# A change to a kernel

A Trainium2 kernel in raw Bass. Each change is traced through the code before it is run; then its result is given, and at the end why.

## The inputs

From the reference program:

~~~python
kernel_name = 'mk_metaformer_d4_conv_nhwc256_r4_3f35fd'
~~~

The reference program's inputs, by name, type and shape:

~~~text
x: float32 [4, 32, 32, 64]
L0_conv_W_in: float32 [256, 64]
L0_conv_conv_w: float32 [128, 1, 4]
L0_conv_conv_b: float32 [128]
L0_conv_W_out: float32 [64, 128]
L0_ffn_Wg: float32 [64, 8]
L0_ffn_bg: float32 [8]
L0_ffn_W1: float32 [8, 64, 256]
L0_ffn_b1: float32 [8, 256]
L0_ffn_W2: float32 [8, 256, 64]
L0_ffn_b2: float32 [8, 64]
L1_conv_rhs: float32 [3, 3, 64, 64]
L1_ffn_Wr: float32 [64, 8]
L1_ffn_br: float32 [8]
L1_ffn_W1: float32 [8, 64, 128]
L1_ffn_b1: float32 [8, 128]
L1_ffn_W2: float32 [8, 128, 64]
L1_ffn_b2: float32 [8, 64]
L1_ffn_gamma: float32 [64]
L1_ffn_beta: float32 [64]
L2_conv_w1: float32 [64, 4]
L2_conv_b1: float32 [4]
L2_conv_w2: float32 [4, 64]
L2_conv_b2: float32 [64]
L2_ffn_W_gat: float32 [64, 16]
L2_ffn_att_src: float32 [4, 4]
L2_ffn_att_dst: float32 [4, 4]
L2_ffn_b_gat: float32 [16]
L2_ffn_ln_gamma: float32 [16]
L2_ffn_ln_beta: float32 [16]
L2_ffn_W1: float32 [4, 64, 128]
L2_ffn_b1: float32 [4, 128]
L2_ffn_W2: float32 [4, 128, 64]
L2_ffn_b2: float32 [4, 64]
L2_ffn_edge_index: int32 [2, 262144]
L3_conv_h: float32 [8]
L3_ffn_router_w: float32 [8, 64]
L3_ffn_w1: float32 [8, 682, 64]
L3_ffn_w2: float32 [8, 64, 682]
L3_ffn_w3: float32 [8, 682, 64]
~~~

## The kernel

This version passes the check below. Parts that the changes do not touch are left out, as marked.

~~~python
from contextlib import ExitStack
import concourse.bass as bass
from concourse import mybir
F32 = mybir.dt.float32
BF16 = mybir.dt.bfloat16
F16 = mybir.dt.float16
I32 = mybir.dt.int32
U32 = mybir.dt.uint32
ALU = mybir.AluOpType
ACT = mybir.ActivationFunctionType
AX = mybir.AxisListType
RMAX = bass.bass_isa.ReduceOp.max
P = 128
B, H, W, C = 4, 32, 32, 64
NT = W
GT = 4
# ... lines 17 to 22 left out
XW = (NT + TAPS - 1) * P
# ... lines 24 to 26 left out
L3F = (8, 114, 6)
MOES = [L0F, L1F, L2F, L3F]
# ... lines 29 to 38 left out
EPP = N_EDGES // P
TOP = 8
SEG = 256
NSEG = EPP // SEG
SEG_ROUNDS = 11
SEG_KEPT = SEG_ROUNDS * TOP
SEG_NEAR = 32
NEAR_LIST = NSEG * SEG_NEAR
FAR_LIST = NSEG * SEG_KEPT
GONE = -1.0e9
FAR_LEAST = -float(NODES * SEG)
BLK = TOP
NBLK = EPP // BLK
LIST_BLOCKS = 20
LISTED = LIST_BLOCKS * BLK
WIN = 16
LIST_SHORT, LIST_LONG = 112, 162
LOWEST = [min(W - WIN, max(0, round(16 * (max(0.0, 1 - (c + 0.5) / LIST_SHORT) + max(0.0, 1 - (c + 0.5) / LIST_LONG)) - 9.5)))
          for c in range(LISTED)]
GATHERS = 4
HOTS = 3
FQ = 64
FARB = 16
FAR_SIDE = 2
FAR_STEPS = FAR_LIST // FARB
assert FAR_LIST % FARB == 0
SRCW = 2 * HEADS + HEADS * HK
DSTW = 2 * HEADS
MSG = HEADS * HK + HEADS
PAD = W + 2
CAPACITY = -(-NODES * 5 // (4 * 8))
QMAX = 127.0
ROUND = 1.5 * 2.0 ** 23
# ... lines 72 to 90 stand in the diff
    def __call__(self, ins):
        ins.then_inc(self.sem, 1)
        self.at += 1
        self.eng.wait_ge(self.sem, self.at if self.i is None else self.i * self.per + self.at)
    def enter(self, i, per):
        self.i, self.per, self.first = i, per, self.at
    def leave(self, times):
        assert self.at - self.first == self.per, (self.at - self.first, self.per)
        self.at = self.first + times * self.per
        self.i = None
def settle(eng, sem):
    eng.sem_inc(sem, 1)
def far_steps(k):
    return range(FAR_STEPS * k // LIST_BLOCKS, FAR_STEPS * (k + 1) // LIST_BLOCKS)
def run_rest(eng, flag, block):
    with eng.If(flag > 0):
        with eng.Fori(0, NBLK) as b:
            block(b)
def build_program(nc, a, out):
    ctx = ExitStack()
    def sb(name, shape, dt=F32):
        return ctx.enter_context(nc.sbuf_tensor(name, shape, dt))
    def sem(name):
        return ctx.enter_context(nc.semaphore(name))
    with ctx:
        X = sb("X", [P, NT, C])
        XC = sb("XC", [P, NT, C])
        Y = sb("Y", [P, NT, C])
        SQ = sb("SQ", [P, NT, C])
        ACC = sb("ACC", [P, NT, C])
        yT = sb("yT", [P, NT * P], F16)
        yg = sb("yg", [P, 2, GT, 2, C], F16)
        ygf = sb("ygf", [P, 2, GT, C])
# ... lines 124 to 130 left out
        identh = sb("identh", [P, P], F16)
        ones = sb("ones", [P, P])
        blk32 = sb("blk32", [P, B])
        iotaP = sb("iotaP", [P, P])
        iotaW = sb("iotaW", [P, W])
# ... lines 136 to 147 left out
        w0in = sb("w0in", [P, 2, 2 * DI], F16)
# ... lines 149 to 152 left out
        gwp = {m: sb(f"gwp{m}", [P, 2, n], F16) for m, n in ((0, 8), (2, 16), (3, 8))}
        gb = [sb(f"gb{m}", [P, 16]) for m in range(4)]
        up = [sb(f"up{m}", [P, 2, e * f * k], F16) for m, (e, k, f) in enumerate(MOES[:3])]
# ... lines 156 to 174 left out
        rcp = sb("rcp", [P, 2, C], F16)
        rh = sb("rh", [P, P])
        before = sb("before", [P, P])
# ... lines 178 to 180 left out
        pick_to = sb("pick_to", [P, SUBS], I32)
        pick_from = sb("pick_from", [P, SUBS], I32)
        tile_expert = sb("tile_expert", [1, TILES], I32)
        pick_gates = sb("pick_gates", [P, PICKS, NT])
        twoid = sb("twoid", [P, C])
        lastsel = sb("lastsel", [P, P])
        halfsel = sb("halfsel", [P, 2, P])
        zerob = sb("zerob", [P, P], BF16)
        iotaQ = sb("iotaQ", [P, FQ, FARB // FAR_SIDE], BF16)
        farkeys = sb("farkeys", [P, EPP])
        farsorted = sb("farsorted", [P, FAR_LIST])
        farhi = sb("farhi", [P, FAR_LIST], BF16)
        farlo = sb("farlo", [P, FAR_LIST], BF16)
        counted = sb("counted", [P, SEG])
        lowest = sb("lowest", [P, LISTED])
        segint = segsrc[:].bitcast(I32)
        over = sb("over", [P, 4])
        counts = sb("counts", [P, 2, 2])
        plan = sb("plan", [P, 4], I32)
        fardst = sb("fardst", [P, NT])
        esrc = ACC[:].rearrange("p t c -> p (t c)").bitcast(I32)
        edst = Y[:].rearrange("p t c -> p (t c)").bitcast(I32)
        farhot = Y[:].rearrange("p t c -> p (t c)").bitcast(BF16).rearrange("p (s k d q c) -> p s k d q c", s=2, k=2, d=FAR_SIDE, q=FQ)
        farcnt = Y[:].rearrange("p t c -> p (t c)")[:, 0:FQ]
        farkeys_int = SQ[:].rearrange("p t c -> p (t c)")[:, 0:2 * FAR_LIST].bitcast(I32).rearrange("p (k n) -> p k n", k=2)
        xbuf = arena[:, 0:XW]
        zs = arena[:, XW:XW + NT * P]
        spread = arena[:, 0:2 * BLK * WIN * MSG].rearrange("p (s c w m) -> p s c w m", s=2, c=BLK, w=WIN)
        spread_all = arena[:, 0:BLK * W * MSG].rearrange("p (c w m) -> p c w m", c=BLK, w=W)
        onehot = arena[:, 5120:5120 + HOTS * BLK * P].rearrange("p (s c q) -> p s c q", s=HOTS, c=BLK)
        hotT = arena[:, 8192:8192 + 2 * BLK * P].rearrange("p (s c q) -> p s c q", s=2, c=BLK)
        ew = arena[:, 10240:10240 + BLK * WIN * 2 * HEADS].rearrange("p (c w k) -> p c w k", c=BLK, w=WIN)
        ee = arena[:, 11264:11264 + BLK * WIN * HEADS].rearrange("p (c w h) -> p c w h", c=BLK, w=WIN)
        raw3 = arena[:, 4096:4096 + 2 * RAW3].rearrange("p (s n) -> p s n", s=2)
        cut3 = arena[:, 4096 + 2 * RAW3:4096 + 2 * RAW3 + ROW3].bitcast(F16).rearrange("p (s n) -> p s n", s=2)
        arena_at = [0]
        def in_arena(n):
# ... lines 218 to 227 stand in the diff
        cum = [yTf[:, 256 * n:256 * (n + 1)].rearrange("p (t e) -> p t e", t=NT) for n in (1, 2)]
        slots = yTf[:, 768:1024].rearrange("p (t e) -> p t e", t=NT)
        pick_slot = yTf[:, 1024:1088].rearrange("p (k t) -> p k t", k=PICKS)
        slot_no = yTf[:, 1088:1152].bitcast(I32)
        slot_part = yTf[:, 1152:1216].bitcast(I32)
        slot_high, slot_low = (yTf[:, 1216 + 32 * k:1248 + 32 * k].bitcast(BF16) for k in range(2))
        n_of = yTf[:, 1280:1288]
        tiles_no = yTf[:, 1288:1296].bitcast(I32)
        tiles_of = yTf[:, 1296:1304]
        first_tile = yTf[:, 1304:1312]
# ... lines 238 to 246 stand in the diff
        nearlist = sil[:].rearrange("p a n -> p (a n)")[:, 512:512 + NEAR_LIST]
        shortlist = sil[:].rearrange("p a n -> p (a n)")[:, 832:832 + LISTED]
        nodes = sil[:].rearrange("p a n -> p (a n)")[:, 0:LISTED].bitcast(I32)
        places = sil[:].rearrange("p a n -> p (a n)")[:, LISTED:2 * LISTED]
        within = sil[:].rearrange("p a n -> p (a n)")[:, 2 * LISTED:3 * LISTED]
        hid = keys[:, 0:4 * GN].rearrange("p (s n) -> p s n", s=4)
        hidp = hS[:].rearrange("p a n -> p (a n)").bitcast(F16).rearrange("p (a k n) -> p a k n", a=12, k=2)
        stage_up, at = [], XW + NT * P
        for e, k, f in MOES[:3]:
            stage_up.append(arena[:, at:at + e * k * f])
            at += e * k * f
        assert at <= 12288
        sil_flat = sil[:].rearrange("p a n -> p (a n)")
        stage_w0 = sil_flat[:, 0:2 * DI]
        stage_gw = {m: sil_flat[:, o:o + n] for m, o, n in ((0, 256, 8), (2, 264, 16), (3, 280, 8))}
        cu = hS[:, 0:2, :]
        csu = hS[:, 2:4, :]
        cy = hS[:, 4:6, :]
        picked_hid = [hS[:, k, :] for k in range(4)]
        picked_up = hS[:, 4:6, :].rearrange("p a n -> p (a n)").bitcast(F16).rearrange("p (u k n) -> p u k n", u=B * PICKS, k=2)
        picked_dn = hS[:, 6, :].rearrange("p (u c) -> p u c", u=B * PICKS)
        picked_ub = hS[:, 7, 0:B * PICKS]
        picked_b2 = hS[0:C, 7, 16:16 + B]
        picked_g = hS[0:8, 7, 32:32 + B]
        pick_rows = hS[:, 7, 64:128].rearrange("p (k b e) -> p k b e", k=2, b=B)
        pick_all = hS[:, 7, 128:192].rearrange("p (k b e) -> p k b e", k=2, b=B)
        pick_tmp = hS[:, 7, 192:256].rearrange("p (k b e) -> p k b e", k=2, b=B)
        pick_mask = hS[:, 7, 256:264].unsqueeze(1)
        pick_at = hS[:, 7, 272:272 + B * PICKS].rearrange("p (b k) -> p b k", b=B)
        pick_gate = hS[:, 7, 288:288 + B * PICKS].rearrange("p (b k) -> p b k", b=B)
        pick_no = hS[:, 7, 304:304 + B * PICKS].bitcast(I32)
        picked_out = arena[0:C, 0:NT * P].rearrange("c (t q) -> c t q", t=NT)
# ... lines 279 to 303 left out
        ps = [ctx.enter_context(nc.psum_tensor(f"ps{n}", [P, 512], F32)) for n in range(8)]
        src_rows = nc.dram_tensor("src_rows", [NODES, SRCW], F32, kind="Internal").ap()
        dst_rows = nc.dram_tensor("dst_rows", [NODES, DSTW], F32, kind="Internal").ap()
        expert_rows = nc.dram_tensor("expert_rows", [8, P, ROW3], F16, kind="Internal").ap()
        token_rows = nc.dram_tensor("token_rows", [NODES, 2 * C], F16, kind="Internal").ap()
# ... lines 309 to 350 left out
        rows_in = [sem(f"rows_in{h}") for h in range(ROW_SLOTS)]
# ... lines 352 to 359 left out
        tile_kept = sem("tile_kept")
        tile_rows = sem("tile_rows")
        rows_cut = sem("rows_cut")
        rows_sent = [sem(f"rows_sent{h}") for h in range(2)]
# ... lines 364 to 424 left out
        def _(sp):
# ... lines 426 to 472 left out
            def load_expert(e):
                for half in range(2):
                    sp.dma_start(raw3[half * C:(half + 1) * C, e % 2, 0:UPS], a["up3"][e]).then_inc(raw_in[e % 2], 16)
                sp.dma_start(raw3[:, e % 2, UPS:RAW3], a["dn3"][e]).then_inc(raw_in[e % 2], 16)
# ... lines 477 to 501 left out
            for i in range(TILES):
# ... lines 503 to 505 left out
                sp.dma_start(expert3[:, i % 3], expert_rows[bass.ds(e, 1)].rearrange("a p n -> p (a n)")).then_inc(expert_in[i % 3], 16)
            for h in range(2):
                sp.wait_ge(rows_sent[h], 16 * SUBS // 2)
# ... lines 509 to 517 left out
        def _(v):
# ... lines 519 to 526 left out
            def bc(ap, shape):
                return ap.to_broadcast(shape)
# ... lines 529 to 630 left out
            def sort_segment(g, e):
# ... lines 632 to 644 left out
                for r in rounds:
                    at = g * SEG_KEPT + r * TOP
                    sort_round(seg[:], farsorted[:, at:at + TOP], GONE)
# ... lines 648 to 650 left out
            def cut_expert(g):
# ... lines 652 to 654 left out
                raw_dn = raw[:, UPS:RAW3].rearrange("p (f c) -> p f c", f=6)
                cut_dn = cuts3[:, 2 * UPS:ROW3].rearrange("p (f k c) -> p f k c", f=6, k=2)
                v.scalar_tensor_tensor(cuts3[:, UPS:2 * UPS], raw[:, 0:UPS], W_SCALE, cuts3[:, 0:UPS], ALU.mult, ALU.subtract).then_inc(raw_cut, 1)
                v.scalar_tensor_tensor(cut_dn[:, :, 1], raw_dn, W_SCALE, cut_dn[:, :, 0], ALU.mult, ALU.subtract).then_inc(raw_cut, 1)
            def sort_list():
# ... lines 660 to 667 left out
                t, part, there = segint[:, 0:LISTED], segdst[:, 0:LISTED].bitcast(I32), segnear[:, 0:LISTED]
                st(v.tensor_scalar(t, shortlist, -1.0, 0.0, ALU.add, ALU.max))
                st(v.tensor_scalar(nodes, t, NODES - 1, None, ALU.bitwise_and))
                st(v.tensor_scalar(part, t, 19, None, ALU.logical_shift_right))
                st(v.tensor_tensor(within, part, lowest[:], ALU.subtract))
                st(v.tensor_scalar(part, t, 12, P - 1, ALU.logical_shift_right, ALU.bitwise_and))
                st(v.tensor_scalar(places, shortlist, 0.5, 1000.0, ALU.is_lt, ALU.mult))
                st(v.tensor_tensor(places, places, part, ALU.subtract))
# ... lines 676 to 682 left out
                st(v.tensor_scalar(far_t[:, 1], far_t[:, 0], 14, None, ALU.logical_shift_right))
                st(v.tensor_copy(farhi[:], far_t[:, 1]))
                st(v.tensor_scalar(far_t[:, 1], far_t[:, 0], 8, FQ - 1, ALU.logical_shift_right, ALU.bitwise_and))
# ... lines 686 to 693 left out
            def pick_experts():
# ... lines 695 to 704 left out
                st(v.scalar_tensor_tensor(pick_tmp[:, 0], bc(iotaW[:, 0:8].unsqueeze(1), [P, B, 8]), 1.0, pick_all[:, 1],
# ... lines 706 to 733 left out
            def experts(m, T, beside=None):
                E, KH, FC = MOES[m]
# ... lines 736 to 740 left out
                    tg = T[:, g * GT:(g + 1) * GT, :]
                    v.wait_ge(bias_done, g + (ROUND0[m] + 2))
                    v.wait_ge(comb_done, g * E + (E // 2 + UNIT0[m]) + 3)
                    st(v.tensor_tensor(tg, tg, ps[7][:, 0:GT * C].rearrange("p (t c) -> p t c", t=GT), ALU.add))
                    v.sem_inc(bias_read, 1)
                def combine(g, e):
                    u = g * E + (e + UNIT0[m])
                    v.wait_ge(down_done, u + 3)
                    v.wait_ge(comb_done, u + 2)
                    for j in range(GT):
                        xt = T[:, g * GT + j, :]
                        ins = v.scalar_tensor_tensor(xt, ps[4 + e % 2][:, j * C:(j + 1) * C], gate[:, g * GT + j, e:e + 1], xt,
                                                     ALU.mult, ALU.add)
                    ins.then_inc(comb_done, 1)
                for g in range(NG):
                    stage_gates(g)
                    for e in range(E):
                        if beside:
                            beside(g, e)
                        combine(g, e)
                        if e == E // 2:
                            add_bias(g)
                v.wait_ge(comb_done, NG * E + UNIT0[m] + 2)
            def list_picks():
                answer("pe")
                total = ps[6][:, 0:NT * 8].rearrange("p (t e) -> p t e", t=NT)
                here = ps[5][:, 0:NT * 8].rearrange("p (t e) -> p t e", t=NT)
                st(v.memset(cum[0][:, 0], 0.0))
                st(v.tensor_copy(cum[0][:, 1:NT], total[:, 0:NT - 1]))
                for n in range(5):
                    a, b, d = cum[n % 2], cum[1 - n % 2], 1 << n
                    st(v.tensor_copy(b[:, 0:d], a[:, 0:d]))
                    st(v.tensor_tensor(b[:, d:NT], a[:, d:NT], a[:, 0:NT - d], ALU.add))
# ... lines 774 to 787 stand in the diff
                st(v.tensor_tensor(slots, slots, here, ALU.add))
                st(v.scalar_tensor_tensor(slots, slots, 1.0, taken, ALU.add, ALU.mult))
                st(v.tensor_reduce(pick_slot[:, 1], slots, AX.X, ALU.max))
                st(v.tensor_reduce(pick_slot[:, 0], slots, AX.X, ALU.add))
                st(v.tensor_tensor(pick_slot[:, 0], pick_slot[:, 0], pick_slot[:, 1], ALU.subtract))
                st(v.tensor_scalar(slot_no, pick_slot.rearrange("p k t -> p (k t)"), -1.0, None, ALU.add))
                st(v.tensor_scalar(slot_part, slot_no, 7, None, ALU.logical_shift_right))
                st(v.tensor_copy(slot_high, slot_part))
                st(v.tensor_scalar(slot_part, slot_no, P - 1, None, ALU.bitwise_and))
                st(v.tensor_copy(slot_low, slot_part))
                v.wait_ge(late_const, LATE_CONSTS)
                for n in range(4):
                    k, t0 = n // 2, n % 2 * (NT // 2)
                    cols = slice(n * (NT // 2), (n + 1) * (NT // 2))
                    v.tensor_tensor(low_hot[k][:, t0:t0 + NT // 2], bc(iotaB[:].unsqueeze(1), [P, NT // 2, P]),
                                    bc(slot_low[:, cols].unsqueeze(2), [P, NT // 2, P]), ALU.is_equal).then_inc(hots_made, 1)
                    shape = [P, NT // 2, SUBS]
                    st(v.tensor_tensor(high_hot[:, cols, 1], bc(iotaB[:, 0:SUBS].unsqueeze(1), shape),
                                       bc(slot_high[:, cols].unsqueeze(2), shape), ALU.is_equal))
                    v.tensor_scalar(high_hot[:, cols, 0], high_hot[:, cols, 1], lanes[:, k:k + 1], None, ALU.mult).then_inc(hots_made, 1)
                    v.wait_ge(hots_made, 3 * n + 2)
                    v.tensor_tensor(high_hot[:, cols, 1], high_hot[:, cols, 1],
                                    bc(after_t[:, t0:t0 + NT // 2].unsqueeze(2), shape), ALU.mult).then_inc(hots_made, 1)
                ask("pe", v.drain())
                answer("pe")
                st(v.tensor_copy(sub_t, ps[4][:, SUBS:2 * SUBS]))
                st(v.tensor_scalar(sub_none, sub_t, 0.5, lanes[:, 2:3], ALU.is_lt, ALU.mult))
                st(v.scalar_tensor_tensor(sub_no, ps[4][:, 0:SUBS], float(NT), sub_t, ALU.mult, ALU.add))
                st(v.scalar_tensor_tensor(pick_to[:], sub_no, -1.0, sub_none, ALU.add, ALU.add))
                v.tensor_scalar(pick_from[:], pick_to[:], NODES - 1, None, ALU.bitwise_and).then_inc(lists_made, 1)
                for k in range(PICKS):
                    st(v.tensor_tensor(cum[0], slots, bc(pick_slot[:, k].unsqueeze(2), [P, NT, 8]), ALU.is_equal))
# ... lines 820 to 826 stand in the diff
                    if n >= 4:
                        v.wait_ge(chunk_low, n - 3)
                    v.scalar_tensor_tensor(hid[:, n % 4], ps[2 + n % 2][:, :], UNSCALE * H_SCALE,
                                           sil[:, n % 2, :], ALU.mult, ALU.mult).then_inc(chunk_hid, 1)
                def low(n):
                    slot = hidp[:, n % (2 * FC)]
                    v.wait_ge(chunk_high, n + 1)
                    v.tensor_tensor(slot[:, 1], hid[:, n % 4], slot[:, 0], ALU.subtract).then_inc(chunk_low, 1)
                def cut_rows(i):
# ... lines 836 to 843 stand in the diff
                        multiply(n)
                    if 0 < n <= N:
                        low(n - 1)
                    i, f = divmod(n, FC)
                    if f == ROWS_AT and 2 <= i < TILES + 2:
                        cut_rows(i - 2)
                for n, ts in enumerate(HALVES):
                    v.wait_ge(picks_in[n], 64)
                    st(v.tensor_tensor(Y[:, ts], Y[:, ts], SQ[:, ts], ALU.add))
                    st(v.tensor_tensor(XC[:, ts], XC[:, ts], ACC[:, ts], ALU.add))
                    for k, part in enumerate((Y, XC)):
                        st(v.tensor_tensor(part[:, ts], part[:, ts], bc(pick_gates[:, k, ts].unsqueeze(2), [P, NT // 2, C]), ALU.mult))
                    st(v.tensor_tensor(X[:, ts], X[:, ts], Y[:, ts], ALU.add))
                    v.tensor_tensor(X[:, ts], X[:, ts], XC[:, ts], ALU.add).then_inc(half_summed, 1)
            layer_norm(X, 1e-6)
            v.wait_ge(w0_in, 80)
            v.wait_ge(pool_const, POOL_CONSTS)
            v.wait_ge(weights_cut, 1)
            turn_groups(T_L0C, group_norm)
            v.wait_ge(w_in, W_LOADS * 16)
            amax, scale, inv = small[0:C, 8:9], small[0:C, 9:10], small[0:C, 10:11]
            st(v.tensor_reduce(amax, rq[:, 0:576], AX.X, ALU.max, apply_absolute_value=True))
            st(v.tensor_scalar(scale, amax, 1e-6, 1.0 / QMAX, ALU.max, ALU.mult))
            st(v.reciprocal(inv, scale))
            ask("pe", round_clip(wqb, rq[:, 0:576], inv, wqf))
            answer("pe")
            st(v.memset(rhsq[:], 0.0))
            wt = ps[2][:, 0:3 * C].bitcast(BF16).rearrange("p (k o) -> p k o", k=6)
            st(v.tensor_copy(rhsq[:, 0:6:2, :], wt[:, 0:6:2, :]))
            st(v.tensor_copy(rhsq[0:C, 1:6:2, :], wt[0:C, 1:6:2, :]))
            ask("pe", v.tensor_copy(SQ[0:C, 0:2, :].rearrange("p a c -> p (a c)"), bc(scale, [C, P])))
            answer("pe")
            st(v.tensor_copy(srow[:], ps[3][:, 0:C]))
# ... lines 877 to 1037 left out
            def count_far(n):
                v.wait_ge(far_counted, n + 1)
                shape = [P, FAR_SIDE, FQ, FARB // FAR_SIDE]
                for k, part in enumerate((farhi, farlo)):
                    v.tensor_tensor(farhot[:, n % 2, k], bc(iotaQ[:].unsqueeze(1), shape),
                                    bc(part[:, n * FARB:(n + 1) * FARB].rearrange("p (d c) -> p d c", d=FAR_SIDE).unsqueeze(2), shape),
                                    ALU.is_equal).then_inc(far_made, 1)
            def add_block(k):
                half, gs, cols = k % 2, gsrc[:, k % GATHERS], slice(k * BLK, (k + 1) * BLK)
                v.tensor_tensor(wmask[:, half], bc(iotaW[:, 0:WIN].unsqueeze(1), [P, BLK, WIN]),
# ... lines 1048 to 1075 left out
            def add_rest(b):
                rs = Steps(v, rest_step)
                rs.i, rs.per = b, 15
                t, part = epart[:, 0], epart[:, 1]
# ... lines 1080 to 1083 left out
                rs(v.tensor_scalar(part, t, 19, None, ALU.logical_shift_right))
                rs(v.tensor_copy(ef[:, 1], part))
                rs(v.tensor_scalar(part, t, 12, P - 1, ALU.logical_shift_right, ALU.bitwise_and))
                rs(v.scalar_tensor_tensor(ei[:, 1], part, float(W), ef[:, 1], ALU.mult, ALU.add))
                rs(v.tensor_scalar(ef[:, 0], kb, 0.5, 1000.0, ALU.is_lt, ALU.mult))
                rs(v.tensor_tensor(ef[:, 0], ef[:, 0], part, ALU.subtract))
                v.sem_inc(rest_listed, 1)
                rs(v.tensor_scalar(t, fk, -1.0, -1.0, ALU.mult, ALU.add))
                for k, (shift, low) in enumerate(((14, (1 << 18) - 1), (8, FQ - 1))):
                    rs(v.tensor_scalar(part, t, shift, low, ALU.logical_shift_right, ALU.bitwise_and))
                    if k == 0:
                        rs(v.tensor_copy(ebits[:, k], part))
                    else:
                        v.tensor_copy(ebits[:, k], part).then_inc(rest_far, 1)
# ... lines 1098 to 1111 left out
                assert rs.at == rs.per, rs.at
                for c in range(BLK):
                    v.scalar_tensor_tensor(spread_all[:, c], bc(iotaW[:].unsqueeze(2), [P, W, MSG]),
# ... lines 1115 to 1221 left out
        def _(s):
# ... lines 1223 to 1235 left out
            def turn_groups(stage, after=None):
                for k in range(NG + 1):
                    if k < NG:
                        s.wait_ge(group_turned, (k + NG * stage + 3))
                        s.activation(yT[:, bass.ds(k * GN, GN)], ps[k % 2][:, 0:GN // 2].bitcast(F16),
                                     ACT.Copy).then_inc(turned_copied, 1)
                    if after and k:
                        after(k - 1, (k - 1) % 2)
            def cut_expert(g):
                half = g % 2
                s.wait_ge(raw_in[half], 48 * (g // 2 + 1))
                raw, cuts3 = raw3[:, half], cut3[:, half]
                raw_dn = raw[:, UPS:RAW3].rearrange("p (f c) -> p f c", f=6)
                cut_dn = cuts3[:, 2 * UPS:ROW3].rearrange("p (f k c) -> p f k c", f=6, k=2)
                s.wait_ge(expert_stored[half], 16 * (g // 2) + 1)
                settle(s, carried)
                s.activation(cuts3[:, 0:UPS], raw[:, 0:UPS], ACT.Copy, scale=W_SCALE)
                s.activation(cut_dn[:, :, 0], raw_dn, ACT.Copy, scale=W_SCALE).then_inc(raw_high, 1)
            def experts(m, beside=None):
                E, KH, FC = MOES[m]
                for g in range(NG):
                    for e in range(E):
                        for f in range(FC):
                            k = e * FC + f
                            n = g * (E * FC) + (k + CHUNK0[m])
                            s.wait_ge(hid_full, n + 3)
                            if f == 0:
                                s.wait_ge(down_done, g * E + (e + UNIT0[m] + 1))
                            s.activation(hS[0:KH, (e % 2) * FC + f, :], ps[k % 2][0:KH, :], ACT.Gelu,
                                         bias=ub[m][0:KH, k:k + 1], scale=UNSCALE).then_inc(hid_act, 1)
                        if e == E // 4:
                            s.wait_ge(gate_turned, g + (ROUND0[m] + 2))
                            s.wait_ge(bias_done, g + (ROUND0[m] + 1))
                            s.activation(gTs[:], ps[6][0:GT * 8, 0:P], ACT.Copy).then_inc(gate_copied, 1)
# ... lines 1270 to 1276 stand in the diff
                    if n >= 2:
                        s.wait_ge(chunk_hid, n - 1)
                    s.activation(sil[:, n % 2], ps[n % 2][:, :], ACT.Silu, scale=UNSCALE).then_inc(chunk_silu, 1)
                def high(n):
                    s.wait_ge(chunk_hid, n + 1)
                    if n % FC == 0 and n >= 2 * FC:
                        s.wait_ge(tile_down, n // FC - 1)
                    s.activation(hidp[:, n % (2 * FC), 0], hid[:, n % 4], ACT.Copy).then_inc(chunk_high, 1)
                def copy_turned(i):
                    s.wait_ge(tile_turned, i + 1)
                    if i >= 2:
                        s.wait_ge(chunk_up, FC * (i - 1))
                    s.activation(tileT[:, i % 2], ps[6][:, 0:TILE // 2].bitcast(F16), ACT.Copy).then_inc(tile_copied, 1)
                def keep(i):
# ... lines 1291 to 1297 stand in the diff
                        silu(n)
                    if 0 < n <= N:
                        high(n - 1)
                    i, f = divmod(n, FC)
                    if f == COPY_AT and i + 1 < TILES:
                        copy_turned(i + 1)
                    if f == KEEP_AT and i:
                        keep(i - 1)
            def experts_picked():
                for n in range(SPANS * B * PICKS):
                    unit, k = divmod(n, PICKS)
                    span, b = divmod(unit, B)
                    if n == 0:
                        s.wait_ge(picks_made, 3 * B * PICKS + 1)
                    s.wait_ge(picked_full, n + 1)
                    if n >= 4:
                        s.wait_ge(picked_down, (n - 4) // PICKS + 1)
                    s.activation(picked_hid[n % 4], ps[n % 2][:, :], ACT.Gelu,
                                 bias=picked_ub[:, b * PICKS + k:b * PICKS + k + 1], scale=UNSCALE).then_inc(picked_act, 1)
                    if n >= PICKS and k == 0:
                        keep_picked(unit - 1)
                keep_picked(SPANS * B - 1)
            def keep_picked(unit):
                span, b = divmod(unit, B)
                s.wait_ge(picked_down, unit + 1)
                s.activation(picked_out[:, span * SPAN_T:(span + 1) * SPAN_T, b * H:(b + 1) * H],
                             ps[4 + unit % 2][0:C, :].rearrange("c (t h) -> c t h", t=SPAN_T), ACT.Identity,
                             bias=picked_b2[:, b:b + 1]).then_inc(picked_kept, 1)
            layer_norm()
            s.wait_ge(w0_in, 80)
            def copy_xz(g, half):
                s.wait_ge(turned_used, g + 3)
                s.activation(xbuf[:, bass.ds(g * GN + (TAPS - 1) * P, GN)], ps[4 + half][:, :], ACT.Copy, scale=UNSCALE).then_inc(xz_copied, 1)
# ... lines 1331 to 1333 left out
            for parts, whole in stages:
                s.activation(parts[:, 0], whole, ACT.Copy, scale=W_SCALE).then_inc(weights_high, 1)
# ... lines 1336 to 1346 left out
            with s.Fori(0, NG // 2) as it:
                for half in range(2):
                    g = it * 2 + half
                    s.wait_ge(q_turned, g + 3)
                    for k, o0, i0 in ((0, 1, 0), (1, 0, 1)):
                        ins = s.activation(
                            qpad[0:C, k, bass.ds(g * GT + 1, GT), :].rearrange("p x (b h) -> p x b h", b=B)[:, :, :, o0:o0 + H - 1],
                            ps[half][0:C, 0:GT * C].bitcast(BF16).rearrange("p (t b h) -> p t b h", t=GT, b=B)[:, :, :, i0:i0 + H - 1],
                            ACT.Copy)
# ... lines 1356 to 1371 left out
            def make_hots(k):
# ... lines 1373 to 1376 left out
                for c in range(BLK):
                    s.activation(offset[:, c], iotaP[:], ACT.Square, bias=places[:, k * BLK + c:k * BLK + c + 1]).then_inc(offset_made, 1)
                s.wait_ge(offset_made, (k + 1) * BLK)
                s.activation(onehot[:, k % HOTS], offset, ACT.Relu, bias=ones[:, 0:1], scale=-1.0).then_inc(hot_made, 1)
            def keep_turned(k):
                for h in range(2):
# ... lines 1383 to 1385 left out
                    s.activation(hotT[:, k % 2, h * BLK // 2:(h + 1) * BLK // 2].rearrange("p c q -> p (c q)"), ps[h][:, :],
                                 ACT.Copy).then_inc(hot_kept, 1)
            def make_rest(b):
                s.wait_ge(rest_listed, b + 1)
                settle(s, carried)
                for c in range(BLK):
                    s.activation(offset[:, c], iotaP[:], ACT.Square, bias=ef[:, 0, c:c + 1]).then_inc(rest_offset, 1)
# ... lines 1393 to 1412 left out
            for k in range(4):
                ins = s.activation(XC[:].rearrange("p t c -> p (t c)")[:, k * 512:(k + 1) * 512], ps[k][:, :], ACT.Copy)
# ... lines 1415 to 1421 left out
        def _(t):
            def turn_groups(stage, product, of=None):
                def turn(k):
# ... lines 1425 to 1428 left out
                    settle(t, carried)
                    for j in range(GT):
                        ins = t.transpose(ps[k % 2][:, j * C:(j + 1) * C].bitcast(F16),
                                          (yg[:, k % 2, j] if of is None else of[:, k * GT + j]).rearrange("p d c -> p (d c)"),
                                          identh[:])
                    ins.then_inc(group_turned, 1)
                turn(0)
                for k in range(NG):
                    if k + 1 < NG:
                        turn(k + 1)
                    t.wait_ge(turned_copied, (k + NG * stage + 3))
                    product(k, k % 2)
            def logits(w, width, base):
                def product(g, half):
                    t.wait_ge(product_read, g + (base + 1))
                    settle(t, carried)
                    for j in range(GT):
                        for k in range(2):
                            ins = t.matmul(ps[2 + half][:, j * width:(j + 1) * width], yT[:, bass.ds(g * GN + j * P, P)],
                                           w[:, k], start=(k == 0), stop=(k == 1))
                    ins.then_inc(turned_used, 1)
                return product
            def list_picks():
                ask()
                of = taken.rearrange("p t e -> p (t e)")
                t.wait_ge(late_const, LATE_CONSTS)
                t.matmul(ps[5][:, 0:NT * 8], before[:], of, start=True, stop=True)
                t.matmul(ps[6][:, 0:NT * 8], ones[:], of, start=True, stop=True).then_inc(pe_done, 1)
                for n in range(2 * NT):
                    if n % (NT // 2) == 0:
                        t.wait_ge(hots_made, 3 * (n // (NT // 2) + 1))
                    ins = t.matmul(ps[4][:, 0:2 * SUBS], low_hot[n // NT][:, n % NT], high_hot[:, n].rearrange("p k q -> p (k q)"),
                                   start=(n == 0), stop=(n == 2 * NT - 1))
# ... lines 1462 to 1468 stand in the diff
                    if f == 0:
                        t.wait_ge(tile_copied, i + 1)
                        t.wait_ge(expert_in[i % 3], 16 * (i // 3 + 1))
# ... lines 1472 to 1495 stand in the diff
                        at = j * C
                        ins = t.transpose(ps[6][:, at:at + C].bitcast(F16), rows3[:, i % ROW_SLOTS, j], identh[:])
                    ins.then_inc(tile_turned, 1)
                def turn_out(i):
                    t.wait_ge(tile_kept, i + 1)
                    if i:
                        t.wait_ge(rows_cut, i)
                    for j in range(TILE // P):
                        at = j * C
                        ins = t.matmul(ps[7][:, at:at + C], kept3[:, i % 2, j * P:(j + 1) * P], twoid[:], start=True, stop=True)
                    ins.then_inc(tile_rows, 1)
                turn_in(0)
                for n in range(N + FC):
                    if n < N:
                        project_up(n)
                    if LAG <= n < N + LAG:
                        project_down(n - LAG)
                    i, f = divmod(n, FC)
                    if f == TURN_AT and i + 1 < TILES:
                        turn_in(i + 1)
                    if f == OUT_AT and i:
                        turn_out(i - 1)
            def experts(m, stage, reads, ups):
                E, KH, FC = MOES[m]
                t.wait_ge(turned_copied, 2 + NG * (stage + 1))
                t.wait_ge(product_read, 2 + reads)
                def project_up(g, e):
                    for f in range(FC):
                        k = e * FC + f
                        n = g * (E * FC) + (k + CHUNK0[m])
                        t.wait_ge(hid_act, n + 1)
                        settle(t, carried)
                        for q, w in enumerate(ups):
                            for part in range(2):
                                ins = t.matmul(ps[2 * q + k % 2][0:KH, :], w[:, part, k * KH:(k + 1) * KH],
                                               yT[:, g * GN:(g + 1) * GN], start=(part == 0), stop=(part == 1))
                        ins.then_inc(hid_full, 1)
                def project_down(g, e):
                    u = g * E + (e + UNIT0[m])
                    t.wait_ge(hid_act, g * (E * FC) + ((e + 1) * FC + CHUNK0[m] + 2))
                    t.wait_ge(comb_done, u + 1)
                    for j in range(GT):
                        for f in range(FC):
                            ins = t.matmul(ps[4 + e % 2][:, j * C:(j + 1) * C],
                                           hS[0:KH, (e % 2) * FC + f, j * P:(j + 1) * P],
                                           dn[m][:, e * FC + f, :], start=(f == 0), stop=(f == FC - 1))
# ... lines 1542 to 1561 left out
            def experts_picked():
                UNITS = SPANS * B
                yTt = yT[:].rearrange("p (t q) -> p t q", t=NT)
                def project_up(n):
# ... lines 1566 to 1569 left out
                    for part in range(2):
                        ins = t.matmul(ps[n % 2][:, :], picked_up[:, b * PICKS + k, part],
                                       yTt[:, span * SPAN_T:(span + 1) * SPAN_T, b * H:(b + 1) * H],
                                       start=(part == 0), stop=(part == 1))
# ... lines 1574 to 1606 left out
            def project_xz(g, half):
                t.wait_ge(xz_copied, g * 2 + 2)
                for bank in range(2):
                    for part in range(2):
                        ins = t.matmul(ps[4 + 2 * bank + half][:, :], w0in[:, part, bank * DI:(bank + 1) * DI],
                                       yT[:, bass.ds(g * GN, GN)], start=(part == 0), stop=(part == 1))
# ... lines 1613 to 1707 left out
            def get_dst(k):
                for h in range(2):
# ... lines 1710 to 1712 left out
                    for c in range(BLK // 2):
                        at = LOWEST[k * BLK + h * BLK // 2 + c]
                        ins = t.matmul(ps[2 + h][:, c * WIN * DSTW:(c + 1) * WIN * DSTW], hotT[:, k % 2, h * BLK // 2 + c],
                                       dtab[:, at:at + WIN, :].rearrange("p w k -> p (w k)"), start=True, stop=True)
                    ins.then_inc(dst_got, 1)
            def add_block(k):
                t.wait_ge(spread_made, k + 1)
                for c in range(BLK):
                    at = LOWEST[k * BLK + c]
                    for h in range(2):
                        first, last = max(at, h * 16), min(at + WIN, h * 16 + 16)
                        if first < last:
                            ins = t.matmul(ps[6 + h][:, (first - h * 16) * MSG:(last - h * 16) * MSG], onehot[:, k % HOTS, c],
                                           spread[:, k % 2, c, first - at:last - at, :].rearrange("p w m -> p (w m)"),
# ... lines 1727 to 1773 left out
        def _(q):
# ... lines 1775 to 1794 left out
            const(q.iota(iotaP[:], [[1, P]], base=0, channel_multiplier=0, allow_small_or_imprecise_dtypes=True))
# ... lines 1796 to 1804 left out
            const(q.iota(iotaW[:], [[1, W]], base=0, channel_multiplier=0, allow_small_or_imprecise_dtypes=True))
# ... lines 1806 to 1828 left out
            for n in sorted(set(LOWEST)):
                at = LOWEST.index(n)
                late_made(q.memset(lowest[:, at:at + LOWEST.count(n)], float(n)))
# ... lines 1832 to 1840 left out
            def gather_block(k):
                if k >= GATHERS:
                    q.wait_ge(spread_made, k - GATHERS + 1)
                for c in range(BLK):
                    at = k * BLK + c
                    q.indirect_dma_start(gsrc[:, k % GATHERS, c], None, src_rows,
                                         bass.IndirectOffsetOnAxis(ap=nodes[:, at:at + 1].bitcast(U32), axis=0)).then_inc(src_in[k % GATHERS], 16)
# ... lines 1848 to 1863 left out
            def gather_rows(n):
                i, j = divmod(n, TILE // P)
                if i >= ROW_SLOTS and j == 0:
                    q.wait_ge(tile_turned, i - ROW_SLOTS + 1)
                q.indirect_dma_start(rows3[:, i % ROW_SLOTS, j], None, token_rows,
                                     bass.IndirectOffsetOnAxis(ap=pick_from[:, n:n + 1].bitcast(U32), axis=0)).then_inc(rows_in[i % ROW_SLOTS], 16)
            def scatter_rows(n):
                i, j = divmod(n, TILE // P)
                if j == 0:
                    q.wait_ge(rows_cut, i + 1)
                if n >= 2:
                    q.wait_ge(rows_sent[n % 2], 16 * (n // 2))
                q.indirect_dma_start(pick_out[n % 2], bass.IndirectOffsetOnAxis(ap=pick_to[:, n:n + 1].bitcast(U32), axis=0),
                                     outrows[:, i % 3, j], None).then_inc(rows_sent[n % 2], 16)
# ... lines 1878 to 1882 left out
            first = ROWS_AHEAD * TILE // P
            for n in range(first):
                gather_rows(n)
            for n in range(SUBS):
                if n + first < SUBS:
                    gather_rows(n + first)
                scatter_rows(n)
def kernel(**inputs):
# ... lines 1891 to 1923 left out
    e, k, f = L3F
    up3 = np.zeros((e, C, 2, UPW), i["L3_ffn_w1"].dtype)
    for n, w in enumerate(("w1", "w3")):
        up3[:, :, n, 0:i[f"L3_ffn_{w}"].shape[1]] = i[f"L3_ffn_{w}"].transpose(0, 2, 1)
    give("up3", up3.reshape(e, C, UPS))
# ... lines 1929 to 1949 left out
    def masks(n, copies):
        half = n // 2
        m = np.zeros((n, FT, n), np.float32)
        for o in range(n):
            for k in range(FT):
                if (o + k) % 2:
                    at = ((o + k - 1) // 2 - (FT // 2 - 1)) % half
                    m[at, FT - 1 - k, o] = 1.0
                    m[half + at, k, o] = 1.0 if k % 2 else -1.0
# ... lines 1959 to 1968 left out
~~~

## The check

Each version is built for the chip and then run in the instruction-level simulator with its race detector on. The run must end, and the outputs must be finite and agree with the reference within bounds. A version can fail by a data race, a semaphore race, a deadlock, NaN or inf, wrong values, a read of memory that it has not written, or a refusal by the build. The simulator fills memory that was never written with NaN and refuses most reads of bytes that still belong to an earlier tile.

## Change 1, to the kernel above

~~~diff
--- before.py
+++ after.py
@@ -72,19 +72,20 @@
 FT = 8
 X_SCALE, W_SCALE = 32.0, 64.0
 UNSCALE = 1.0 / (X_SCALE * W_SCALE)
-TILE = 512
+TILE = 256
 TILES = (PICKS * NODES + 8 * (TILE - 1)) // TILE
 SUBS = TILES * TILE // P
 UPW = 6 * 114 + P - 114
 UPS = 2 * UPW
 ROW3 = 2 * UPS + 6 * 2 * C
 RAW3 = UPS + 6 * C
-LAG = 4
-TURN_AT, COPY_AT, KEEP_AT, OUT_AT, ROWS_AT = 3, 4, 4, 5, 1
+PAIRS = 3
+LAG = 2
+TURN_AT, COPY_AT, KEEP_AT, OUT_AT, ROWS_AT = 1, 2, 2, 2, 0
 H_SCALE = 1.0 / 8
 DN_UNSCALE = 1.0 / (H_SCALE * W_SCALE)
 TRASH = PICKS * NODES
-ROW_SLOTS, ROWS_AHEAD = 8, 5
+ROW_SLOTS, ROWS_AHEAD = 16, 10
 class Steps:
     def __init__(self, eng, sem):
         self.eng, self.sem, self.at, self.i, self.per, self.first = eng, sem, 0, None, 0, 0
@@ -218,10 +219,10 @@
             arena_at[0] += n
             return arena[:, arena_at[0] - n:arena_at[0]]
         expert3 = in_arena(3 * ROW3 // 2).bitcast(F16).rearrange("p (s n) -> p s n", s=3)
-        rows3 = in_arena(ROW_SLOTS * 4 * C).bitcast(F16).rearrange("p (s j c) -> p s j c", s=ROW_SLOTS, j=4)
+        rows3 = in_arena(ROW_SLOTS * 2 * C).bitcast(F16).rearrange("p (s j c) -> p s j c", s=ROW_SLOTS, j=2)
         tileT = in_arena(TILE).bitcast(F16).rearrange("p (s n) -> p s n", s=2)
         kept3 = in_arena(2 * TILE).rearrange("p (s n) -> p s n", s=2)
-        outrows = in_arena(3 * 4 * C).rearrange("p (s j c) -> p s j c", s=3, j=4)
+        outrows = in_arena(3 * 2 * C).rearrange("p (s j c) -> p s j c", s=3, j=2)
         xnorm = ACC[:].rearrange("p t c -> p (t c)").bitcast(F16).rearrange("p (t k c) -> p t k c", t=NT, k=2)
         yTf = yT[:].bitcast(F32)
         taken = yTf[:, 0:256].rearrange("p (t e) -> p t e", t=NT)
@@ -238,9 +239,9 @@
         earlier = yTf[:, 1312:1376].rearrange("p (e f) -> p e f", e=8)
         passed = yTf[0:1, 1376:1376 + TILES * 7].rearrange("p (i e) -> p i e", i=TILES)
         expert_sum = yTf[0:1, 1376 + TILES * 7:1376 + TILES * 8]
-        sub_t = yTf[:, 1600:1600 + SUBS]
-        sub_none = yTf[:, 1700:1700 + SUBS]
-        sub_no = yTf[:, 1800:1800 + SUBS]
+        sub_t = yTf[:, 1700:1700 + SUBS]
+        sub_none = yTf[:, 1800:1800 + SUBS]
+        sub_no = yTf[:, 1900:1900 + SUBS]
         low_hot = [z[:].rearrange("p t c -> p (t c)").bitcast(BF16).rearrange("p (n q) -> p n q", q=P) for z in (Y, XC)]
         high_hot = hS[:].rearrange("p a n -> p (a n)").bitcast(BF16)[:, 0:2 * NT * 2 * SUBS].rearrange(
             "p (n k q) -> p n k q", n=2 * NT, k=2)
@@ -774,14 +775,14 @@
                 ahead = cum[1]
                 st(v.tensor_tensor(n_of, ahead[:, NT - 1], total[:, NT - 1], ALU.add))
                 st(v.tensor_scalar(tiles_no, n_of, float(TILE - 1), None, ALU.add))
-                st(v.tensor_scalar(tiles_no, tiles_no, 9, None, ALU.logical_shift_right))
+                st(v.tensor_scalar(tiles_no, tiles_no, 8, None, ALU.logical_shift_right))
                 st(v.tensor_copy(tiles_of, tiles_no))
                 count8 = iotaW[:, 0:8]
                 st(v.tensor_tensor(earlier, bc(count8.unsqueeze(1), [P, 8, 8]), bc(count8.unsqueeze(2), [P, 8, 8]), ALU.is_lt))
                 st(v.tensor_tensor(earlier, earlier, bc(tiles_of.unsqueeze(1), [P, 8, 8]), ALU.mult))
                 st(v.tensor_reduce(first_tile, earlier, AX.X, ALU.add))
                 st(v.tensor_tensor(passed, bc(first_tile[0:1, 1:8].unsqueeze(1), [1, TILES, 7]),
-                                   bc(iotaW[0:1, 0:TILES].unsqueeze(2), [1, TILES, 7]), ALU.is_le))
+                                   bc(iotaP[0:1, 0:TILES].unsqueeze(2), [1, TILES, 7]), ALU.is_le))
                 st(v.tensor_reduce(expert_sum, passed, AX.X, ALU.add))
                 v.tensor_copy(tile_expert[:], expert_sum).then_inc(experts_known, 1)
                 st(v.scalar_tensor_tensor(slots, bc(first_tile.unsqueeze(1), [P, NT, 8]), float(TILE), ahead, ALU.mult, ALU.add))
@@ -820,7 +821,7 @@
                     st(v.tensor_tensor(cum[0], cum[0], gate[:], ALU.mult))
                     st(v.tensor_reduce(pick_gates[:, k], cum[0], AX.X, ALU.add))
             def experts3():
-                FC = L3F[2]
+                FC = PAIRS
                 N = TILES * FC
                 def multiply(n):
                     v.wait_ge(chunk_silu, n + 1)
@@ -836,8 +837,8 @@
                     v.wait_ge(tile_rows, i + 1)
                     if i >= 3:
                         for h in range(2):
-                            v.wait_ge(rows_sent[h], 32 * (i - 2))
-                    v.tensor_scalar(outrows[:, i % 3].rearrange("p j c -> p (j c)"), ps[7][:, 0:GT * C],
+                            v.wait_ge(rows_sent[h], 16 * (i - 2))
+                    v.tensor_scalar(outrows[:, i % 3].rearrange("p j c -> p (j c)"), ps[7][:, 0:TILE // P * C],
                                     DN_UNSCALE, None, ALU.mult).then_inc(rows_cut, 1)
                 for n in range(N + 2 * FC + ROWS_AT + 1):
                     if n < N:
@@ -1270,7 +1271,7 @@
                         if e == E // 4 + 1 and beside:
                             beside(g)
             def experts3():
-                FC = L3F[2]
+                FC = PAIRS
                 N = TILES * FC
                 def silu(n):
                     s.wait_ge(chunk_up, n + 1)
@@ -1291,7 +1292,7 @@
                     s.wait_ge(tile_down, i + 1)
                     if i >= 2:
                         s.wait_ge(tile_rows, i - 1)
-                    s.activation(kept3[:, i % 2], ps[4 + i % 2][:, :], ACT.Copy).then_inc(tile_kept, 1)
+                    s.activation(kept3[:, i % 2], ps[4 + i % 2][:, 0:TILE], ACT.Copy).then_inc(tile_kept, 1)
                 copy_turned(0)
                 for n in range(N + FC):
                     if n < N:
@@ -1462,7 +1463,7 @@
                 ask()
                 t.drain().then_inc(pe_done, 1)
             def experts3():
-                FC, KH = L3F[2], L3F[1]
+                FC, KH = PAIRS, L3F[1]
                 N = TILES * FC
                 def project_up(n):
                     i, f = divmod(n, FC)
@@ -1472,24 +1473,27 @@
                     if n >= 2:
                         t.wait_ge(chunk_hid, n - 1)
                     for q in range(2):
-                        for part in range(2):
-                            at = part * UPS + q * UPW + f * KH
-                            ins = t.matmul(ps[2 * q + n % 2][:, :], expert3[:, i % 3, at:at + P], tileT[:, i % 2],
-                                           start=(part == 0), stop=(part == 1))
+                        for h in range(2):
+                            for part in range(2):
+                                at = part * UPS + q * UPW + (2 * f + h) * KH
+                                ins = t.matmul(ps[2 * q + n % 2][:, h * TILE:(h + 1) * TILE], expert3[:, i % 3, at:at + P],
+                                               tileT[:, i % 2], start=(part == 0), stop=(part == 1))
                     ins.then_inc(chunk_up, 1)
                 def project_down(n):
                     i, f = divmod(n, FC)
                     t.wait_ge(chunk_low, n + 1)
                     if f == 0 and i >= 2:
                         t.wait_ge(tile_kept, i - 1)
-                    at = 2 * UPS + f * P
-                    for part in range(2):
-                        ins = t.matmul(ps[4 + i % 2][:, :], expert3[:, i % 3, at:at + P], hidp[:, n % (2 * FC), part],
-                                       start=(f == 0 and part == 0), stop=(f == FC - 1 and part == 1))
+                    for h in range(2):
+                        at = 2 * UPS + (2 * f + h) * P
+                        for part in range(2):
+                            ins = t.matmul(ps[4 + i % 2][:, 0:TILE], expert3[:, i % 3, at:at + P],
+                                           hidp[:, n % (2 * FC), part, h * TILE:(h + 1) * TILE],
+                                           start=(f == 0 and h == 0 and part == 0), stop=(f == FC - 1 and h == 1 and part == 1))
                     if f == FC - 1:
                         ins.then_inc(tile_down, 1)
                 def turn_in(i):
-                    t.wait_ge(rows_in[i % ROW_SLOTS], 64 * (i // ROW_SLOTS + 1))
+                    t.wait_ge(rows_in[i % ROW_SLOTS], 32 * (i // ROW_SLOTS + 1))
                     if i:
                         t.wait_ge(tile_copied, i)
                     for j in range(TILE // P):
~~~

### Trace

1. The hunks, in order.
   - Constants: TILE 512→256; PAIRS=3; LAG=2; TURN/COPY/KEEP/OUT/ROWS_AT = 1,2,2,2,0; ROW_SLOTS 16; ROWS_AHEAD 10.
   - Arena: `rows3`, `outrows` with j=2; `tileT` and `kept3` shrink with TILE.
   - `yTf`: `sub_t`, `sub_none`, `sub_no` move to 1700, 1800, 1900.
   - `list_picks`: shift 9→8; `iotaW`→`iotaP`.
   - Vector `experts3`: FC=3, `rows_sent` wait 32→16 per tile, 128 columns of `ps[7]`.
   - Scalar `experts3`: FC=3, `keep` reads 256 columns of `ps[4/5]`.
   - Tensor `experts3`: up and down products split into halves h; `rows_in` wait 64→32.

2. Counts. PICKS*NODES = 8192. TILES = (8192+8*255)//256 = 10232//256 = 39, and SUBS = 39*256/128 = 78. The sum of ceil(n_e/256) over eight experts is at most floor(10232/256) = 39, so every expert's rounded-up tiles fit.

3. Tile numbers. Does the index row still reach 39? `iotaW` is `[P, W]` with 32 columns, too few; the new line reads `iotaP[0:1, 0:TILES]`, a `[P, P]` F32 tensor holding 0..127 from `const(q.iota(iotaP[:], ...))`. Vector executes `v.wait_ge(pool_const, POOL_CONSTS)` long before. The shift `(n+255)>>8` matches TILE=256, and `float(TILE)` follows in `slots`.

4. Scratch in `yTf`, which has 4096 F16 = 2048 words. `passed` takes 1376..1649 (39*7=273), `expert_sum` 1649..1688. The old `sub_t` at 1600 would collide; 1700..1778, 1800..1878 and 1900..1978 are clear of it and of each other. `high_hot` needs 64*2*78 = 9984 BF16, fewer than the former 64*2*92. `ps[4][:, 0:2*SUBS]` is 156 columns of one bank. `iotaB[:, 0:SUBS]` shrinks too. Any other alias of words 1900..1978 would lie in left-out lines.

5. Arena. UPW=698, UPS=1396, ROW3=3560. `expert3` takes 0..5340. `rows3` takes 16*2*64=2048 words, 5340..7388, as before, and in F16 splits to 16x2x128, matching a `token_rows` row of 2*C. `tileT` is 7388..7644, 2x256 F16. `kept3` is 7644..8156 and `outrows` 8156..8540; the former total was 9692, so it only shrinks.
   `raw3` ends at 4096+3560=7656, so `kept3` now touches its last 12 words. Is that ordered? `keep(0)` waits `tile_down`, whose matmuls need `expert_in`, the load of rows that came through the cut of `raw3`. The exact store waits of the sync engine are left out, and `tileT` and `rows3` also lie over `raw3`.

6. Gather and turn. Per tile two gathers add 32 to `rows_in[i%16]`; `turn_in(0)` waits 32, `turn_in(16)` 64, `turn_in(38)` 32*3=96. Reuse for tile 16 waits `tile_turned` ≥ 1, so slot 0 was consumed. Transposes write `ps[6]` words 0..128, `copy_turned` reads `0:TILE//2` = 128 words = 256 F16 into `tileT[:, i%2]`. Slot reuse waits `chunk_up >= 3*(i-1)`, exactly all chunks of tile i-2.

7. Up product. `at` peaks at q*698 + 5*114, and +128 reaches 698: inside the row. Does the second `start=True` in the same bank harm the first half? PSUM's page of the Trainium skill says `first_mm` clears bits over the whole bank and not data. The h=0 group has finished both parts before h=1 starts, so its sums stay. Both halves fill all 512 columns before `chunk_up`, which is incremented on the last matmul; the Trainium skill's TensorE page has matmuls complete in program order. `silu` and the multiply then read initialised data.

8. Bank reuse of `ps[n%2]` and `ps[2+n%2]`: `project_up(n)` waits `chunk_hid >= n-1`, so multiply(n-2) is done, and that followed silu(n-2).

9. Down product. For tile i, three f, two h, two parts accumulate in `ps[4+i%2][:, 0:256]`; start holds only for f=h=part=0, stop only for the final one, and `ins` at f=2 is that final matmul. Weight blocks 2f+h cover 0..5; hidden columns h*256 match the up halves. Interleaved up matmuls use other banks. `keep` reads exactly 256 columns, and a new group waits `tile_kept >= i-1`, so the bank was evacuated.
   `hidp` uses slots n%6 of 12. `high` at n=6 waits `tile_down >= 1`, tile 0 finished; `low` follows `chunk_high`. `hid` slot n%4 is guarded by `chunk_low >= n-3`.

10. Loop ends, N=117. Tensor runs n=0..119: down(116) at n=118 and turn_out(38) at n=119 (i=39, f=2). Scalar's last keep(38) is also n=119. Vector runs to n=123; cut_rows(38) falls at i=40, n=120. All are reached.

11. Does the tighter schedule deadlock? Middle trip i=10:
   - Tensor step 29: up(29), down(27), turn_out(8).
   - down(27) needs low(27), Vector step 28, which needs multiply(28), so silu(28) and up(28), issued at Tensor step 28.
   - turn_out(8) needs keep(8), Scalar step 29: silu(29) needs up(29), just issued; high(28) needs multiply(28); copy_turned(10) needs turn_in(10), Tensor step 28; keep(8) needs down(26), Tensor step 28.
   - Vector step 30: cut_rows(8) needs turn_out(8). Tensor step 30 needs multiply(28) and copy_turned(10), both earlier.
   - up(0) needs turn_in(0) and copy_turned(0), both before the loops.
   Every wait points backwards.

12. Pool queue. It gathers 20 subs first, then gather n+20 before scatter n. Blocked at the scatter of tile j, it has issued gathers through tile j+9 at least; cut_rows(j) needs turning only to about tile j+2. The gather of tile j+10 needs tile j-6 turned, also earlier.

13. Scatter counts. Each tile sends one DMA per parity, +16. `cut_rows(i)` waits 16*(i-2), so tile i-3, the last owner of `outrows[:, i%3]`, is out on both. The final wait is 16*78//2=624 = 39*16. Output width `TILE // P * C` = 128 equals 2*64. `turn_out` overwrites `ps[7]` only after `rows_cut >= i`.

14. Build. `rows_in` takes eight more semaphores; the total is formed in left-out lines and cannot be summed here. New matmul widths of 256 stay within one bank, and operands keep dtype and partitions.

15. Nothing traced fails. The riskiest new access is the second `start=True` in a half-used bank, closed by the finished h=0 group in the `for h` / `for part` order. The residual risk is the left-out semaphore total and sync-engine lines. The forecast is a pass.

Verdict before the run: it passes the check (chance of passing: 87 in 100).

### Result

The version passed the check.

## Why change 1 passed

A near version deadlocked:

~~~text
DeadlockException: Deadlock detected!
simulate(): machine quiescent with 21 timeline(s) still parked — deadlock:
  core 0 I-11534: parked on SemWait { wait: SyncWait { sync_type: semaphore, id: 148, ant_name: Some("rows_in0"), wait_mode: sem_ge_imm, wait_value: Some(64), wait_reg: None }, receive_overhead_ns: 29 }
  core 0 I-14329: parked on SemWait { wait: SyncWait { sync_type: semaphore, id: 174, ant_name: Some("rows_cut"), wait_mode: sem_ge_imm, wait_value: Some(1), wait_reg: None }, receive_overhead_ns: 8 }
[cut]
~~~

From that version to this one:

~~~diff
--- before.py
+++ after.py
@@ -838,5 +838,5 @@
                     if i >= 3:
                         for h in range(2):
-                            v.wait_ge(rows_sent[h], 32 * (i - 2))
+                            v.wait_ge(rows_sent[h], 16 * (i - 2))
                     v.tensor_scalar(outrows[:, i % 3].rearrange("p j c -> p (j c)"), ps[7][:, 0:TILE // P * C],
                                     DN_UNSCALE, None, ALU.mult).then_inc(rows_cut, 1)
@@ -1494,5 +1494,5 @@
                         ins.then_inc(tile_down, 1)
                 def turn_in(i):
-                    t.wait_ge(rows_in[i % ROW_SLOTS], 64 * (i // ROW_SLOTS + 1))
+                    t.wait_ge(rows_in[i % ROW_SLOTS], 32 * (i // ROW_SLOTS + 1))
                     if i:
                         t.wait_ge(tile_copied, i)
~~~

The pass hangs on DMA counts being rescaled with the tile. `TILE // P` falls from 4 to 2, so one tile adds 2*16 = 32 to `rows_in[i % ROW_SLOTS]`, and the new wait is `32 * (i // ROW_SLOTS + 1)`.

The near version kept 64 there. Its message shows `rows_in0` awaiting 64: tile 0's two gathers supply only 32. The next user of slot 0 is tile 16, whose gather waits for `tile_turned`, which the stuck `turn_in` never increments. The Pool queue (likely the second printed wait, `rows_cut` at 1) stops earlier still, at the first scatter, after 21 gathers.

The other differing wait was a second deadlock, not run. Each tile sends one scatter per parity, 16 on each `rows_sent[h]`. With `32 * (i - 2)`, `cut_rows(5)` wants 96 while the five finished tiles give 80; i=3 and i=4 still pass (48 against 32, 64 against 64). With `16 * (i - 2)` the wait covers exactly tiles 0 to i-3, the last owner of `outrows[:, i % 3]` included.

The rule comes from the code: a wait must not exceed the increments that can arrive before it.

On a chip. No chip run of this version is shown, and a pass in the simulator leaves that open.

The trace in hindsight. The forecast was right. Steps 6 and 13 decided it: they recount 32 per tile on `rows_in` and 16 per tile and parity on `rows_sent`, the two counts the near version had wrong; steps 11 and 12 show the rest of the cycle open.

False detail: step 11 labels its trip "i=10", but Tensor step 29 gives `divmod(29, 3)` = (9, 2), so i is 9; its dependencies are those of i=9 and hold.

Step 5 rests the `raw3` overlap on left-out store waits, and step 14 leaves the semaphore total unsummed. The pass settles both for the simulator and the build.

To carry over. When a tile size changes, recount every semaphore threshold fed by per-tile DMAs as the DMAs per tile on that semaphore times 16. Then test each wait at the first trip and at later ones, since an oversized per-tile step may block only some trips in, as `cut_rows(5)` would.
